# A hand-synchronised two-layer LoRA kernel (adapted linear layer, then gated MLP) in split float32r arithmetic, with dynamic per-engine loops over feature blocks

A Trainium2 kernel in raw Bass, reviewed for correctness before it was run.

## The reference

~~~python
import numpy as np
import jax
import jax.numpy as jnp
def _softmax(x, axis=-1):
    return jax.nn.softmax(x, axis=axis)
def _gelu(x):
    return jax.nn.gelu(x, approximate=True)
def _silu(x):
    return jax.nn.silu(x)
def _sigmoid(x):
    return jax.nn.sigmoid(x)
def _layernorm(x, axis=-1, eps=1e-05):
    m = jnp.mean(x, axis=axis, keepdims=True)
    v = jnp.var(x, axis=axis, keepdims=True)
    return (x - m) / jnp.sqrt(v + eps)
def _scatter_add(tgt, idx, src, axis=0):
    return tgt.at[idx].add(src)
def _segment_sum(src, seg, n):
    return jax.ops.segment_sum(src, seg, n)
kernel_name = 'mk_cond_resid_d2_seqx_r8_403dd4'
def setup_inputs(seed: int=0):
    np.random.seed(seed)
    _w = jnp.asarray
    def _rec_inputs():
        import jax
        import jax.numpy as jnp
        _rk = jax.random.key(seed)
        x = -0.000125 + 0.9999 * jax.random.normal(jax.random.fold_in(_rk, 1), (8, 128, 512), jnp.float32)
        _lenS = 128 - jax.random.randint(jax.random.fold_in(_rk, 7), (8,), 0, max(1, 128 // 4) + 1, jnp.int32)
        _lenS2 = 128 - jax.random.randint(jax.random.fold_in(_rk, 8), (8,), 0, max(1, 128 // 4) + 1, jnp.int32)
        itok_B_0_23 = jax.random.randint(jax.random.fold_in(_rk, 11), (8,), 0, 24, jnp.int32)
        itok_B_2_6 = jax.random.randint(jax.random.fold_in(_rk, 12), (8,), 2, 7, jnp.int32)
        return (x, itok_B_0_23, itok_B_2_6)
    x, itok_B_0_23, itok_B_2_6 = _rec_inputs()
    def _L0_cond_setup():
        import jax, jax.numpy as jnp
        import numpy as np
        R = 16
        ALPHA = 32
        SCALING = ALPHA / R
        SLOTS = 32
        IN_F = 512
        OUT_F = 512
        B, T = (8, 128)
        key = jax.random.key(seed)
        k1, k2, k3, k4, k5, k6 = jax.random.split(key, 6)
        x = jax.random.normal(k1, (B, T, IN_F), dtype=jnp.float32)
        adapter_mapping = jax.random.randint(k2, (B,), 0, SLOTS, dtype=jnp.int32)
        W = jax.random.normal(k3, (OUT_F, IN_F), dtype=jnp.float32) * 0.02
        b = jax.random.normal(k4, (OUT_F,), dtype=jnp.float32) * 0.02
        lora_As = jax.random.normal(k5, (SLOTS, IN_F, R), dtype=jnp.float32) * 0.02
        lora_Bs = jax.random.normal(k6, (SLOTS, R, OUT_F), dtype=jnp.float32) * 0.02
        return {'x': x, 'adapter_mapping': adapter_mapping, 'W': W, 'b': b, 'lora_As': lora_As, 'lora_Bs': lora_Bs}
    _L0_cond_all = _L0_cond_setup()
    _L0_cond_in = {k: v for k, v in _L0_cond_all.items() if k in ('W', 'b', 'lora_As', 'lora_Bs')}
    del _L0_cond_all
    def _L1_cond_setup():
        import jax, jax.numpy as jnp
        import numpy as np
        B, N, H, F = (4, 64, 512, 1376)
        L, R, RANK = (1, 16, 16)
        SCALE = 0.5
        key = jax.random.key(seed)
        ks = jax.random.split(key, 12)
        nrm = lambda k, shape, fan: jax.random.normal(k, shape, jnp.float32) * fan ** (-0.5)
        inp = {'x': jax.random.normal(ks[0], (B, N, H), jnp.float32), 'W_gate': nrm(ks[1], (F, H), H), 'W_up': nrm(ks[2], (F, H), H), 'W_down': nrm(ks[3], (H, F), F), 'A_gate': nrm(ks[4], (L, R, RANK, H), H), 'B_gate': nrm(ks[5], (L, R, F, RANK), RANK), 'A_up': nrm(ks[6], (L, R, RANK, H), H), 'B_up': nrm(ks[7], (L, R, F, RANK), RANK), 'A_down': nrm(ks[8], (L, R, RANK, F), F), 'B_down': nrm(ks[9], (L, R, H, RANK), RANK), 'lora_indices': jax.random.randint(ks[10], (B,), 0, R), 'layer_idx': 0}
        return inp
    _L1_cond_all = _L1_cond_setup()
    _L1_cond_in = {k: v for k, v in _L1_cond_all.items() if k in ('W_gate', 'W_up', 'W_down', 'A_gate', 'B_gate', 'A_up', 'B_up', 'A_down', 'B_down')}
    del _L1_cond_all
    return {'x': x, 'itok_B_0_23': itok_B_0_23, 'itok_B_2_6': itok_B_2_6, 'L0_cond_W': _L0_cond_in['W'], 'L0_cond_b': _L0_cond_in['b'], 'L0_cond_lora_As': _L0_cond_in['lora_As'], 'L0_cond_lora_Bs': _L0_cond_in['lora_Bs'], 'L1_cond_W_gate': _L1_cond_in['W_gate'], 'L1_cond_W_up': _L1_cond_in['W_up'], 'L1_cond_W_down': _L1_cond_in['W_down'], 'L1_cond_A_gate': _L1_cond_in['A_gate'], 'L1_cond_B_gate': _L1_cond_in['B_gate'], 'L1_cond_A_up': _L1_cond_in['A_up'], 'L1_cond_B_up': _L1_cond_in['B_up'], 'L1_cond_A_down': _L1_cond_in['A_down'], 'L1_cond_B_down': _L1_cond_in['B_down']}
def reference(x, itok_B_0_23, itok_B_2_6, L0_cond_W, L0_cond_b, L0_cond_lora_As, L0_cond_lora_Bs, L1_cond_W_gate, L1_cond_W_up, L1_cond_W_down, L1_cond_A_gate, L1_cond_B_gate, L1_cond_A_up, L1_cond_B_up, L1_cond_A_down, L1_cond_B_down):
    import jax
    import jax.numpy as jnp
    def _L0_cond_ref(x, adapter_mapping, W, b, lora_As, lora_Bs):
        import jax, jax.numpy as jnp
        import numpy as np
        R = 16
        ALPHA = 32
        SCALING = ALPHA / R
        SLOTS = 32
        IN_F = 512
        OUT_F = 512
        B, T = (8, 128)
        base_out = jnp.einsum('bti,oi->bto', x, W) + b
        A = lora_As[adapter_mapping]
        Bm = lora_Bs[adapter_mapping]
        lora_h = jnp.einsum('bti,bir->btr', x, A)
        lora_out = jnp.einsum('btr,bro->bto', lora_h, Bm)
        return base_out + lora_out * SCALING
    def _L1_cond_ref(x, W_gate, W_up, W_down, A_gate, B_gate, A_up, B_up, A_down, B_down, lora_indices, layer_idx):
        import jax, jax.numpy as jnp
        import numpy as np
        B, N, H, F = (4, 64, 512, 1376)
        L, R, RANK = (1, 16, 16)
        SCALE = 0.5
        def lora_add(base, inp, A, B):
            Ab = A[layer_idx][lora_indices]
            Bb = B[layer_idx][lora_indices]
            t = jnp.einsum('bri,bni->bnr', Ab, inp)
            return base + jnp.einsum('bor,bnr->bno', Bb, t) * SCALE
        gate = lora_add(jnp.einsum('bnh,fh->bnf', x, W_gate), x, A_gate, B_gate)
        up = lora_add(jnp.einsum('bnh,fh->bnf', x, W_up), x, A_up, B_up)
        act = jax.nn.silu(gate) * up
        down = lora_add(jnp.einsum('bnf,hf->bnh', act, W_down), act, A_down, B_down)
        return down
    x = x + _L0_cond_ref(x, itok_B_0_23, L0_cond_W, L0_cond_b, L0_cond_lora_As, L0_cond_lora_Bs)
    x = x + _L1_cond_ref(x, L1_cond_W_gate, L1_cond_W_up, L1_cond_W_down, L1_cond_A_gate, L1_cond_B_gate, L1_cond_A_up, L1_cond_B_up, L1_cond_A_down, L1_cond_B_down, itok_B_2_6, 0)
    return x
_drawn_inputs = setup_inputs
def setup_inputs(seed=0):
    import zlib
    import numpy as np
    out = dict(_drawn_inputs(seed))
    spreads = {}
    factors = {'L0_cond_b': 2.825}
    for name, (base, spread) in spreads.items():
        noise = np.random.default_rng([zlib.crc32(name.encode()), seed]).standard_normal(out[name].shape)
        drawn = base * np.exp(spread * noise) if base else spread * noise
        out[name] = jnp.asarray(drawn.astype(out[name].dtype))
    for name, factor in factors.items():
        out[name] = (out[name] * factor).astype(out[name].dtype)
    return out
~~~

## The kernel

A first version; none has passed the check yet.

The kernel computes x + L0(x), then adds a gated MLP whose gate, up and down projections carry per-sequence LoRA adapters. Every fp32 matmul operand is split into a rounded float32r high part and a remainder, and in the main products three float32r products stand in for one fp32 product. The four hi/lo cross terms of each LoRA B product are packed into the four partition quadrants of a single matmul. Five engines run their own instruction streams, double-buffering weights, LoRA rows and activations with counting semaphores and a credit of two, while the down projection's LoRA A sum stays open in PSUM across all blocks.

~~~python
from contextlib import ExitStack
import concourse.bass as bass
from concourse import mybir
P = 128
F32 = mybir.dt.float32
F32R = mybir.dt.float32r
I32 = mybir.dt.int32
ALU = mybir.AluOpType
ACT = mybir.ActivationFunctionType
SEQS, SEQ_LEN, H, F, RANK = 8, 128, 512, 1376, 16
SLOTS0, SLOTS1 = 32, 16
TOKENS = SEQS * SEQ_LEN
HALF = TOKENS // 2
PAIRS = SEQS // 2
PAIR = 2 * SEQ_LEN
KT = H // P
FT = -(-F // P)
F_LAST = F - (FT - 1) * P
BLOCK = 4
BLOCKS = (FT - 1) // BLOCK
TAIL = FT - BLOCKS * BLOCK
BW = 2 * P
STAGE_A = KT // 2
STAGE_F = STAGE_A + 1
STAGE_BF = KT // 2
STAGE_BD = STAGE_BF + FT
C_MASK0, C_MASK1, C_SB, C_LB, C_ST, C_LT = 0, PAIR, 2 * PAIR, 2 * PAIR + 1, 2 * PAIR + 2, 2 * PAIR + 3
C_COLS = 2 * PAIR + 4
CREDIT = 2
def build(nc, xT, idx0, idx1, w0T, bias, a0, b0, wgT, wuT, agu, bgu, wdT, ad, ad_last, bd, consts, outT):
    with ExitStack() as ctx:
        def sb(name, shape, dt=F32):
            return ctx.enter_context(nc.sbuf_tensor(name, shape, dt))
        def bank(name):
            return ctx.enter_context(nc.psum_tensor(name, [P, HALF], F32))
        def sem(name):
            return ctx.enter_context(nc.semaphore(name))
        b0_rows = nc.dram_tensor("b0_rows", (SEQS * RANK, H), F32, kind="Internal").ap()
        bgu_rows = nc.dram_tensor("bgu_rows", (SEQS * RANK, 2 * F), F32, kind="Internal").ap()
        bd_rows = nc.dram_tensor("bd_rows", (SEQS * RANK, H), F32, kind="Internal").ap()
        idx = sb("idx", [1, 2 * SEQS], I32)
        cst = sb("cst", [P, C_COLS])
        bias_sb = sb("bias_sb", [P, KT])
        x = sb("x", [P, KT, TOKENS])
        x1_hi = sb("x1_hi", [P, KT, TOKENS], F32R)
        x1_lo = sb("x1_lo", [P, KT, TOKENS], F32R)
        act_hi = sb("act_hi", [P, BLOCK, TOKENS], F32R)
        act_lo = sb("act_lo", [P, BLOCK, TOKENS], F32R)
        raw_w = sb("raw_w", [P, 2, 2, KT, P])
        w_hi = sb("w_hi", [P, 2, 2, KT, P], F32R)
        w_lo = sb("w_lo", [P, 2, 2, KT, P], F32R)
        raw_agu = sb("raw_agu", [P, SEQS, 2, KT, RANK])
        raw_b = sb("raw_b", [P, 2, PAIRS, 2, P])
        b_x = sb("b_x", [P, 2, PAIRS, 2, P], F32R)
        raw_d = sb("raw_d", [P, 2, BLOCK, P])
        wd_hi = sb("wd_hi", [P, 2, BLOCK, P], F32R)
        wd_lo = sb("wd_lo", [P, 2, BLOCK, P], F32R)
        raw_a = sb("raw_a", [P, SEQS, BLOCK, RANK])
        a_x = sb("a_x", [P, BLOCK, 2, 2, 4 * RANK], F32R)
        t_low = sb("t_low", [P, PAIR])
        t_sum = sb("t_sum", [P, PAIR])
        t_gu = sb("t_gu", [P, PAIR])
        zeros = sb("zeros", [P, HALF], F32R)
        t_rep = sb("t_rep", [P, 2, 2, PAIR])
        t_x = sb("t_x", [P, PAIRS, PAIR], F32R)
        tgu_x = sb("tgu_x", [P, PAIRS, 2, PAIR], F32R)
        sil = sb("sil", [P, 2, HALF])
        act = sb("act", [P, 2, HALF])
        t_bank = [bank("t_bank0"), bank("t_bank1")]
        d_bank = [bank("d_bank0"), bank("d_bank1")]
        gu_bank = [[bank(f"gu_bank{h}{o}") for o in range(2)] for h in range(2)]
        wide = [gu_bank[0][0], gu_bank[0][1], gu_bank[1][0], gu_bank[1][1]]
        l0_bank = wide + [d_bank[0], d_bank[1], wide[0], wide[1]]
        tail_bank = [d_bank[0], d_bank[1]] + wide + [d_bank[0], d_bank[1]]
        idx_in, cst_in = sem("idx_in"), sem("cst_in")
        x_in = [[sem(f"x_in{h}{k}") for k in range(KT)] for h in range(2)]
        w_in = [[sem(f"w_in{s}{o}") for o in range(2)] for s in range(2)]
        agu_in, a0_in, ad_in = sem("agu_in"), sem("a0_in"), sem("ad_in")
        b0_gathered, bgu_gathered, bd_gathered = sem("b0_gathered"), sem("bgu_gathered"), sem("bd_gathered")
        b_in = [sem("b_in0"), sem("b_in1")]
        d_in = [sem("d_in0"), sem("d_in1")]
        w_hi_ok, w_ok, w_free = sem("w_hi_ok"), sem("w_ok"), sem("w_free")
        w0_hi_ok, w0_ok = sem("w0_hi_ok"), sem("w0_ok")
        b_hi_ok, b_ok = sem("b_hi_ok"), sem("b_ok")
        d_hi_ok, d_ok, d_free = sem("d_hi_ok"), sem("d_ok"), sem("d_free")
        a_hi_ok, a_ok, a_free = sem("a_hi_ok"), sem("a_ok"), sem("a_free")
        x_hi_ok, x_lo_dve, x_lo_pool = sem("x_hi_ok"), sem("x_lo_dve"), sem("x_lo_pool")
        t_psum_ok, t_step, t_rep_ok, t_hi_ok, t_ok = (
            sem("t_psum_ok"), sem("t_step"), sem("t_rep_ok"), sem("t_hi_ok"), sem("t_ok"))
        l0_ok, x1_ok, x1_hi_ok, x1_lo_ok = sem("l0_ok"), sem("x1_ok"), sem("x1_hi_ok"), sem("x1_lo_ok")
        gate_ok, up_ok, silu_ok, act_ok = sem("gate_ok"), sem("up_ok"), sem("silu_ok"), sem("act_ok")
        act_hi_ok, act_lo_ok = sem("act_hi_ok"), sem("act_lo_ok")
        down_ok, added = sem("down_ok"), sem("added")
        zeros_ok, out_done = sem("zeros_ok"), sem("out_done")
        def cols(h):
            return slice(h * HALF, (h + 1) * HALF)
        def f32(ap):
            return ap.bitcast(F32)
        def w_in_count(s):
            return 16 * (s // 2 + 1 - (1 if s % 2 == STAGE_A % 2 else 0)) if s > STAGE_A else 16
        def f_in_count(b, j):
            return b * (16 * BLOCK // 2) + w_in_count(STAGE_F + j)
        def b_in_count(b, j):
            return b * (64 * BLOCK // 2) + 64 * ((STAGE_BF + j) // 2 + 1)
        def w_slot(j):
            return (STAGE_F + j) % 2
        def b_slot(j):
            return (STAGE_BF + j) % 2
        def agu_views(w, s):
            half, a, e = s // 4, s % 4 // 2, s % 2
            to = w[:, STAGE_A % 2, half, :, 64 * a:64 * a + 64].rearrange("p k (o e r) -> p k o e r", o=2, e=2)
            return to[:, :, :, e, :], raw_agu[:, s].rearrange("p o k r -> p k o r")
        def a_part(h, part):
            return a_x[:, :, h, part, :].rearrange("p k (s r) -> p k s r", s=SEQS // 2)
        def a_whole(h):
            return raw_a[:, h * SEQS // 2:(h + 1) * SEQS // 2].rearrange("p s k r -> p k s r")
        block = ctx.enter_context(nc.Block())
        @block.sync
        def _(sp):
            sp.dma_start(idx[:, 0:SEQS], idx0).then_inc(idx_in, 16)
            sp.dma_start(idx[:, SEQS:], idx1).then_inc(idx_in, 16)
            def load_w0(s):
                for o in range(2):
                    sp.dma_start(raw_w[:, s, o, :, :], w0T[2 * s + o]).then_inc(w_in[s][o], 16)
            def load_b(slot, rows, c0, width, done):
                for q in range(4):
                    src = rows[:, bass.ds(c0, width)].rearrange("(a p) f -> p a f", a=PAIRS)
                    dst = raw_b[32 * q:32 * q + 32, slot, :, :, :].rearrange("p a o f -> p a (o f)")
                    sp.dma_start(dst[:, :, 0:width], src).then_inc(done, 16)
            load_w0(0)
            sp.wait_ge(idx_in, 32)
            slot0 = [sp.value_load(idx[0:1, s:s + 1], min_val=0, max_val=SLOTS0 - 1) for s in range(SEQS)]
            for s in range(SEQS):
                sp.dma_start(b0_rows[s * RANK:(s + 1) * RANK, :],
                             b0[bass.ds(slot0[s], 1)].rearrange("a r f -> (a r) f")).then_inc(b0_gathered, 16)
            for s in range(SEQS):
                sp.dma_start(raw_a[:, s, :, :],
                             a0[bass.ds(slot0[s], 1)].rearrange("a p k r -> (a p) k r")).then_inc(a0_in, 16)
            load_w0(1)
            sp.wait_ge(b0_gathered, 16 * SEQS)
            load_b(0, b0_rows, 0, BW, b_in[0])
            load_b(1, b0_rows, BW, BW, b_in[1])
            slot1 = [sp.value_load(idx[0:1, SEQS + s:SEQS + s + 1], min_val=0, max_val=SLOTS1 - 1)
                     for s in range(SEQS)]
            for s in range(SEQS):
                sp.dma_start(raw_agu[:, s, :, :, :],
                             agu[bass.ds(slot1[s], 1)].rearrange("a p o k r -> (a p) o k r")).then_inc(agu_in, 16)
            for s in range(SEQS):
                sp.dma_start(bgu_rows[s * RANK:(s + 1) * RANK, :],
                             bgu[bass.ds(slot1[s], 1)].rearrange("a r f -> (a r) f")).then_inc(bgu_gathered, 16)
                sp.dma_start(bd_rows[s * RANK:(s + 1) * RANK, :],
                             bd[bass.ds(slot1[s], 1)].rearrange("a r f -> (a r) f")).then_inc(bd_gathered, 16)
            sp.wait_ge(bgu_gathered, 16 * SEQS)
            def load_f_tile(b, j):
                t = b * BLOCK + j
                last = j == TAIL - 1 and isinstance(b, int)
                width = F_LAST if last else P
                sp.wait_ge(w_ok, t + (STAGE_F - 1))
                for o, w in ((0, wgT), (1, wuT)):
                    src = w[:, bass.ds(t * P, width)].rearrange("(k p) f -> p k f", p=P)
                    sp.dma_start(raw_w[:, w_slot(j), o, :, 0:width], src).then_inc(w_in[w_slot(j)][o], 16)
                sp.wait_ge(b_ok, t + (STAGE_BF - 1))
                if not last:
                    load_b(b_slot(j), bgu_rows, t * BW, BW, b_in[b_slot(j)])
                else:
                    for q in range(4):
                        for o in range(2):
                            src = bgu_rows[:, t * BW + o * width:t * BW + (o + 1) * width]
                            sp.dma_start(raw_b[32 * q:32 * q + 32, b_slot(j), :, o, 0:width],
                                         src.rearrange("(a p) f -> p a f", a=PAIRS)).then_inc(b_in[b_slot(j)], 16)
            def load_down(b, tiles):
                tail = isinstance(b, int)
                sp.wait_ge(a_ok, b + 1)
                for s in range(SEQS):
                    whole = tiles - 1 if tail else tiles
                    src = ad[bass.ds(slot1[s], 1), :, bass.ds(b * BLOCK, whole), :]
                    sp.dma_start(raw_a[:, s, 0:whole, :], src.rearrange("a p k r -> (a p) k r")).then_inc(ad_in, 16)
                    if tail:
                        src = ad_last[bass.ds(slot1[s], 1)].rearrange("a p r -> (a p) r")
                        sp.dma_start(raw_a[0:F_LAST, s, whole, :], src).then_inc(ad_in, 16)
                for ht in range(KT):
                    sp.wait_ge(d_ok, b * KT + (ht + 1))
                    f0 = b * (BLOCK * P)
                    if not tail:
                        src = wdT[bass.ds(f0, tiles * P), ht * P:(ht + 1) * P].rearrange("(k p) f -> p k f", p=P)
                        sp.dma_start(raw_d[:, ht % 2, :, :], src).then_inc(d_in[ht % 2], 16)
                    else:
                        whole = tiles - 1
                        src = wdT[f0:f0 + whole * P, ht * P:(ht + 1) * P].rearrange("(k p) f -> p k f", p=P)
                        sp.dma_start(raw_d[:, ht % 2, 0:whole, :], src).then_inc(d_in[ht % 2], 16)
                        sp.dma_start(raw_d[0:F_LAST, ht % 2, whole, :],
                                     wdT[f0 + whole * P:F, ht * P:(ht + 1) * P]).then_inc(d_in[ht % 2], 16)
            with sp.Fori(0, BLOCKS) as b:
                for j in range(BLOCK):
                    load_f_tile(b, j)
                load_down(b, BLOCK)
            for j in range(TAIL):
                load_f_tile(BLOCKS, j)
            load_down(BLOCKS, TAIL)
            sp.wait_ge(bd_gathered, 16 * SEQS)
            for o in range(KT // 2):
                sp.wait_ge(b_ok, STAGE_BD + o - 1)
                load_b((STAGE_BD + o) % 2, bd_rows, o * BW, BW, b_in[(STAGE_BD + o) % 2])
            for ht in range(KT):
                for h in range(2):
                    sp.wait_ge(added, CREDIT + BLOCKS * 2 * KT + 2 * ht + h + 1)
                    sp.dma_start(outT[ht, :, cols(h)], x[:, ht, cols(h)]).then_inc(out_done, 16)
            sp.wait_ge(out_done, 16 * 2 * KT)
        @block.scalar
        def _(eng):
            eng.sem_inc(silu_ok, CREDIT)
            for k in range(KT):
                eng.dma_start(x[:, k, cols(0)], xT[0, k]).then_inc(x_in[0][k], 16)
            eng.dma_start(cst[:, :], consts).then_inc(cst_in, 16)
            eng.dma_start(bias_sb[:, :], bias).then_inc(cst_in, 16)
            for k in range(KT):
                eng.dma_start(x[:, k, cols(1)], xT[1, k]).then_inc(x_in[1][k], 16)
            def round_to(out, in_, scale=1.0):
                return eng.activation(out, in_, ACT.Copy, scale=scale)
            def x_hi(h, k):
                eng.wait_ge(x_in[h][k], 16)
                round_to(act_hi[:, k, cols(h)], x[:, k, cols(h)]).then_inc(x_hi_ok, 1)
            def w_hi_part(slot):
                round_to(w_hi[:, slot], raw_w[:, slot]).then_inc(w_hi_ok, 1)
            def b_hi_part(slot):
                round_to(b_x[:, slot], raw_b[:, slot], cst[:, C_SB:C_SB + 1]).then_inc(b_hi_ok, 1)
            def a_hi_part():
                for h in range(2):
                    last = round_to(a_part(h, 0), a_whole(h))
                last.then_inc(a_hi_ok, 1)
            def t_hi_part(n, out, in_):
                eng.wait_ge(t_rep_ok, n)
                round_to(out, in_, cst[:, C_ST:C_ST + 1]).then_inc(t_hi_ok, 1)
            def x1_hi_part(h, ot):
                eng.wait_ge(x1_ok, h * KT + ot + 1)
                round_to(x1_hi[:, ot, cols(h)], x[:, ot, cols(h)]).then_inc(x1_hi_ok, 1)
            eng.wait_ge(w_in[0][0], 16)
            round_to(w_hi[:, 0, 0], raw_w[:, 0, 0]).then_inc(w0_hi_ok, 1)
            for k in range(KT):
                x_hi(0, k)
            eng.wait_ge(w_in[0][1], 16)
            round_to(w_hi[:, 0, 1], raw_w[:, 0, 1]).then_inc(w_hi_ok, 1)
            eng.wait_ge(a0_in, 16 * SEQS)
            a_hi_part()
            eng.wait_ge(w_in[1][0], 16)
            eng.wait_ge(w_in[1][1], 16)
            w_hi_part(1)
            for k in range(KT):
                x_hi(1, k)
            eng.wait_ge(cst_in, 32)
            for s in range(2):
                eng.wait_ge(b_in[s], 64)
                b_hi_part(s)
            for h in range(2):
                t_hi_part(h + 1, t_x[:, 2 * h:2 * h + 2, :], t_rep[:, 0])
                for ot in range(2):
                    x1_hi_part(0, 2 * h + ot)
            x1_hi_part(1, 0)
            x1_hi_part(1, 1)
            eng.wait_ge(agu_in, 16 * SEQS)
            eng.wait_ge(w_free, 1)
            for s in range(SEQS):
                dst, src = agu_views(w_hi, s)
                last = round_to(dst, src)
            last.then_inc(w_hi_ok, 1)
            x1_hi_part(1, 2)
            x1_hi_part(1, 3)
            def w_f_hi(b, j):
                for o in range(2):
                    eng.wait_ge(w_in[w_slot(j)][o], f_in_count(b, j))
                eng.wait_ge(w_free, b * BLOCK + (STAGE_F + j - 1))
                w_hi_part(w_slot(j))
            def b_f_hi(b, j, more=0):
                eng.wait_ge(b_in[b_slot(j)], b_in_count(b, j) + more)
                if j > 0:
                    eng.wait_ge(up_ok, b * (2 * BLOCK) + (2 * j - 2))
                b_hi_part(b_slot(j))
            def a_d_hi(b, landed):
                eng.wait_ge(ad_in, landed)
                eng.wait_ge(a_free, b)
                a_hi_part()
            def d_hi_part(b, ht, landed):
                eng.wait_ge(d_in[ht % 2], landed)
                if ht >= 2 and isinstance(b, int):
                    eng.wait_ge(d_free, ht - 1)
                elif ht >= 2:
                    eng.wait_ge(down_ok, b * (2 * KT) + (2 * ht - 2))
                round_to(wd_hi[:, ht % 2], raw_d[:, ht % 2]).then_inc(d_hi_ok, 1)
            def gate_tile(b, j, rows):
                for h in range(2):
                    n = 2 * (b * BLOCK + j) + h
                    eng.wait_ge(gate_ok, n + 1)
                    eng.wait_ge(act_ok, n + 1)
                    eng.activation(sil[0:rows, h], gu_bank[h][0][0:rows], ACT.Silu).then_inc(silu_ok, 1)
                for h in range(2):
                    n = 2 * (b * BLOCK + j) + h
                    eng.wait_ge(act_ok, CREDIT + n + 1)
                    round_to(act_hi[0:rows, j, cols(h)], act[0:rows, h]).then_inc(act_hi_ok, 1)
            w_f_hi(0, 0)
            b_f_hi(0, 0)
            for h in range(2):
                t_hi_part(3 + h, tgu_x[:, 2 * h:2 * h + 2, :, :],
                          t_rep[:, :, :, :].rearrange("p o a t -> p a o t"))
            with eng.Fori(0, BLOCKS) as b:
                for j in range(BLOCK):
                    if j + 1 < BLOCK:
                        w_f_hi(b, j + 1)
                        b_f_hi(b, j + 1)
                    if j == 2:
                        a_d_hi(b, 16 * SEQS * (b + 1))
                    if j == 3:
                        for ht in range(2):
                            d_hi_part(b, ht, 32 * b + 16)
                    gate_tile(b, j, P)
                w_f_hi(b, BLOCK)
                b_f_hi(b, BLOCK)
                for ht in range(2, KT):
                    d_hi_part(b, ht, 32 * b + 32)
            d_base = 32 * BLOCKS
            for j in range(TAIL):
                if j + 1 < TAIL:
                    w_f_hi(BLOCKS, j + 1)
                    b_f_hi(BLOCKS, j + 1, 64 if j + 1 == TAIL - 1 else 0)
                if j == 1:
                    a_d_hi(BLOCKS, 16 * SEQS * (BLOCKS + 2))
                    d_hi_part(BLOCKS, 0, d_base + 32)
                if j == 2:
                    d_hi_part(BLOCKS, 1, d_base + 32)
                gate_tile(BLOCKS, j, P if j + 1 < TAIL else F_LAST)
            for o in range(KT // 2):
                b_f_hi(BLOCKS, TAIL + o, 64 if (STAGE_BD + o) % 2 == b_slot(TAIL - 1) else 0)
            for h in range(2):
                t_hi_part(5 + h, t_x[:, 2 * h:2 * h + 2, :], t_rep[:, 0])
            for ht in range(2, KT):
                d_hi_part(BLOCKS, ht, d_base + 64)
        @block.vector
        def _(eng):
            eng.sem_inc(act_ok, CREDIT)
            eng.sem_inc(d_ok, CREDIT)
            eng.sem_inc(added, CREDIT)
            def minus(out, whole, hi):
                return eng.tensor_tensor(out, whole, f32(hi), ALU.subtract)
            def x_lo(n, k):
                eng.wait_ge(x_hi_ok, n)
                minus(act_lo[:, k, cols(0)], x[:, k, cols(0)], act_hi[:, k, cols(0)]).then_inc(x_lo_dve, 1)
            def w_lo_part(n, slot):
                eng.wait_ge(w_hi_ok, n)
                minus(w_lo[:, slot], raw_w[:, slot], w_hi[:, slot]).then_inc(w_ok, 1)
            def b_lo_part(n, slot):
                eng.wait_ge(b_hi_ok, n)
                eng.scalar_tensor_tensor(out=b_x[:, slot].rearrange("p a o f -> p (a o f)"),
                                         in0=raw_b[:, slot].rearrange("p a o f -> p (a o f)"),
                                         scalar=cst[:, C_LB:C_LB + 1],
                                         in1=f32(b_x[:, slot].rearrange("p a o f -> p (a o f)")),
                                         op0=ALU.mult, op1=ALU.add).then_inc(b_ok, 1)
            def a_lo_part(n):
                eng.wait_ge(a_hi_ok, n)
                for h in range(2):
                    last = minus(a_part(h, 1), a_whole(h), a_part(h, 0))
                last.then_inc(a_ok, 1)
            steps = [0]
            def step(op):
                op.then_inc(t_step, 1)
                steps[0] += 1
            def all_steps():
                eng.wait_ge(t_step, steps[0])
            def t_summed(n, h, mask):
                eng.wait_ge(t_psum_ok, n)
                ps = t_bank[h]
                for a in range(2):
                    row, col = slice(32 * a, 32 * a + 32), slice(a * PAIR, (a + 1) * PAIR)
                    step(eng.tensor_copy(t_low[row, :], ps[64 + 32 * a:96 + 32 * a, col]))
                all_steps()
                for a in range(2):
                    row, col = slice(32 * a, 32 * a + 32), slice(a * PAIR, (a + 1) * PAIR)
                    step(eng.tensor_tensor(t_sum[row, :], ps[row, col], t_low[row, :], ALU.add))
                all_steps()
                for a in range(2):
                    row = slice(32 * a, 32 * a + 32)
                    for q in range(4):
                        last = eng.tensor_tensor(t_rep[32 * q:32 * q + 32, 0, a, :], t_sum[row, :],
                                                 cst[row, mask:mask + PAIR], ALU.mult)
                last.then_inc(t_rep_ok, 1)
            def t_gate_up(n, h):
                eng.wait_ge(t_psum_ok, n)
                for a in range(2):
                    col = slice(a * PAIR, (a + 1) * PAIR)
                    row = slice(64 * a, 64 * a + 64)
                    step(eng.tensor_tensor(t_gu[row, :], d_bank[h][row, col], cst[row, C_MASK1:C_MASK1 + PAIR],
                                           ALU.mult))
                all_steps()
                for a in range(2):
                    for o in range(2):
                        from_row = slice(64 * a + 32 * o, 64 * a + 32 * o + 32)
                        for q in range(4):
                            last = eng.tensor_copy(t_rep[32 * q:32 * q + 32, o, a, :], t_gu[from_row, :])
                last.then_inc(t_rep_ok, 1)
            def t_lo_part(n, out, in_):
                eng.wait_ge(t_hi_ok, n)
                eng.scalar_tensor_tensor(out=out, in0=in_, scalar=cst[:, C_LT:C_LT + 1], in1=f32(out),
                                         op0=ALU.mult, op1=ALU.add).then_inc(t_ok, 1)
            def t_lo_of_half(n, h):
                t_lo_part(n, t_x[:, 2 * h:2 * h + 2, :].rearrange("p a t -> p (a t)"),
                          t_rep[:, 0].rearrange("p a t -> p (a t)"))
            def x1_part(h, ot):
                eng.wait_ge(l0_ok, h * KT + ot + 1)
                eng.scalar_tensor_tensor(out=x[:, ot, cols(h)], in0=l0_bank[h * KT + ot][:, :],
                                         scalar=bias_sb[:, ot:ot + 1], in1=x[:, ot, cols(h)],
                                         op0=ALU.add, op1=ALU.add).then_inc(x1_ok, 1)
            eng.wait_ge(w0_hi_ok, 1)
            minus(w_lo[:, 0, 0], raw_w[:, 0, 0], w_hi[:, 0, 0]).then_inc(w0_ok, 1)
            x_lo(1, 0)
            x_lo(3, 2)
            eng.wait_ge(w_hi_ok, 1)
            minus(w_lo[:, 0, 1], raw_w[:, 0, 1], w_hi[:, 0, 1]).then_inc(w_ok, 1)
            a_lo_part(1)
            w_lo_part(2, 1)
            b_lo_part(1, 0)
            b_lo_part(2, 1)
            for h in range(2):
                t_summed(h + 1, h, C_MASK0)
                t_lo_of_half(h + 1, h)
                for ot in range(2):
                    x1_part(0, 2 * h + ot)
            x1_part(1, 0)
            x1_part(1, 1)
            eng.wait_ge(w_hi_ok, STAGE_A + 1)
            for s in range(SEQS):
                hi, src = agu_views(w_hi, s)
                dst, _ = agu_views(w_lo, s)
                last = minus(dst, src, hi)
            last.then_inc(w_ok, 1)
            x1_part(1, 2)
            x1_part(1, 3)
            def w_f_lo(b, j):
                w_lo_part(b * BLOCK + (STAGE_F + j + 1), w_slot(j))
            def b_f_lo(b, j):
                b_lo_part(b * BLOCK + (STAGE_BF + j + 1), b_slot(j))
            def d_lo_part(b, ht):
                eng.wait_ge(d_hi_ok, b * KT + (ht + 1))
                minus(wd_lo[:, ht % 2], raw_d[:, ht % 2], wd_hi[:, ht % 2]).then_inc(d_ok, 1)
            def up_tile(b, j, rows):
                for h in range(2):
                    n = 2 * (b * BLOCK + j) + h
                    eng.wait_ge(up_ok, n + 1)
                    eng.wait_ge(silu_ok, CREDIT + n + 1)
                    eng.wait_ge(act_lo_ok, n + 1)
                    eng.tensor_tensor(act[0:rows, h], gu_bank[h][1][0:rows], sil[0:rows, h],
                                      ALU.mult).then_inc(act_ok, 1)
            def add_down(b, ht, banks):
                for h in range(2):
                    eng.wait_ge(down_ok, b * (2 * KT) + (2 * ht + h + 1))
                    eng.tensor_tensor(x[:, ht, cols(h)], banks[h][:, :], x[:, ht, cols(h)],
                                      ALU.add).then_inc(added, 1)
            w_f_lo(0, 0)
            b_f_lo(0, 0)
            for h in range(2):
                t_gate_up(3 + h, h)
                for a in range(2):
                    eng.wait_ge(t_hi_ok, 3 + h)
                    last = eng.scalar_tensor_tensor(
                        out=tgu_x[:, 2 * h + a, :, :], in0=t_rep[:, :, a, :], scalar=cst[:, C_LT:C_LT + 1],
                        in1=f32(tgu_x[:, 2 * h + a, :, :]), op0=ALU.mult, op1=ALU.add)
                last.then_inc(t_ok, 1)
            with eng.Fori(0, BLOCKS) as b:
                for j in range(BLOCK):
                    if j + 1 < BLOCK:
                        w_f_lo(b, j + 1)
                        b_f_lo(b, j + 1)
                    if j == 2:
                        a_lo_part(b + 2)
                    if j == 3:
                        d_lo_part(b, 0)
                        d_lo_part(b, 1)
                    up_tile(b, j, P)
                w_f_lo(b, BLOCK)
                b_f_lo(b, BLOCK)
                for ht in range(KT):
                    add_down(b, ht, d_bank)
                    if ht + 2 < KT:
                        d_lo_part(b, ht + 2)
            for j in range(TAIL):
                if j + 1 < TAIL:
                    w_f_lo(BLOCKS, j + 1)
                    b_f_lo(BLOCKS, j + 1)
                if j == 1:
                    a_lo_part(BLOCKS + 2)
                    d_lo_part(BLOCKS, 0)
                if j == 2:
                    d_lo_part(BLOCKS, 1)
                up_tile(BLOCKS, j, P if j + 1 < TAIL else F_LAST)
            for o in range(KT // 2):
                b_f_lo(BLOCKS, TAIL + o)
            for h in range(2):
                t_summed(5 + h, h, C_MASK1)
                t_lo_of_half(5 + h, h)
            for ht in range(KT):
                if ht < 2:
                    d_lo_part(BLOCKS, ht + 2)
                add_down(BLOCKS, ht, tail_bank[2 * ht:2 * ht + 2])
        @block.gpsimd
        def _(eng):
            eng.sem_inc(act_lo_ok, CREDIT)
            eng.memset(f32(zeros[:, :]), 0.0).then_inc(zeros_ok, 1)
            def minus(out, whole, hi):
                return eng.tensor_tensor(out, whole, f32(hi), ALU.subtract)
            for h, k in [(0, 1), (0, 3)] + [(1, k) for k in range(KT)]:
                eng.wait_ge(x_hi_ok, h * KT + k + 1)
                minus(act_lo[:, k, cols(h)], x[:, k, cols(h)], act_hi[:, k, cols(h)]).then_inc(x_lo_pool, 1)
            for h in range(2):
                for ot in range(KT):
                    eng.wait_ge(x1_hi_ok, h * KT + ot + 1)
                    minus(x1_lo[:, ot, cols(h)], x[:, ot, cols(h)], x1_hi[:, ot, cols(h)]).then_inc(x1_lo_ok, 1)
            def act_lo_tile(b, j, rows):
                for h in range(2):
                    eng.wait_ge(act_hi_ok, 2 * (b * BLOCK + j) + h + 1)
                    minus(act_lo[0:rows, j, cols(h)], act[0:rows, h],
                          act_hi[0:rows, j, cols(h)]).then_inc(act_lo_ok, 1)
            with eng.Fori(0, BLOCKS) as b:
                for j in range(BLOCK):
                    act_lo_tile(b, j, P)
            for j in range(TAIL):
                act_lo_tile(BLOCKS, j, P if j + 1 < TAIL else F_LAST)
        @block.tensor
        def _(eng):
            def split_product(out, hi, lo, in_hi, in_lo, start, stop=False):
                eng.matmul(out, hi, in_hi, start=start, stop=False)
                eng.matmul(out, hi, in_lo, start=False, stop=False)
                return eng.matmul(out, lo, in_hi, start=False, stop=stop)
            def wide_sum(out, slot, o, in_hi, in_lo, h, stop=False):
                for k in range(KT):
                    last = split_product(out, w_hi[:, slot, o, k, :], w_lo[:, slot, o, k, :],
                                         in_hi[:, k, cols(h)], in_lo[:, k, cols(h)], k == 0,
                                         stop and k == KT - 1)
                return last
            def lora(out, slot, o, t, h):
                for a in range(2):
                    last = eng.matmul(out[:, a * PAIR:(a + 1) * PAIR], b_x[:, slot, 2 * h + a, o, :],
                                      t[:, 2 * h + a, :], start=False, stop=a == 1)
                return last
            def l0_main(h, ot):
                return wide_sum(l0_bank[h * KT + ot][:, :], ot // 2, ot % 2, act_hi, act_lo, h)
            def project(out, h, n_k, start, first, k_rows=P, stop=True):
                for k in range(n_k):
                    if first is not None:
                        eng.wait_ge(act_lo_ok, first + 2 * k)
                    rows = slice(0, k_rows if k == n_k - 1 else P)
                    for v in (act_hi, act_lo):
                        last = eng.matmul(out, a_x[rows, k, h, :, :].rearrange("p v c -> p (v c)"),
                                          v[rows, k, cols(h)], start=start and k == 0 and v is act_hi,
                                          stop=stop and k == n_k - 1 and v is act_lo)
                return last
            def l0_lora(h, ot):
                return lora(l0_bank[h * KT + ot], ot // 2, ot % 2, t_x, h).then_inc(l0_ok, 1)
            eng.wait_ge(w0_ok, 1)
            for k in range(KT):
                if k % 2 == 0:
                    eng.wait_ge(x_lo_dve, k // 2 + 1)
                else:
                    eng.wait_ge(x_lo_pool, k // 2 + 1)
                split_product(l0_bank[0][:, :], w_hi[:, 0, 0, k, :], w_lo[:, 0, 0, k, :],
                              act_hi[:, k, cols(0)], act_lo[:, k, cols(0)], k == 0)
            eng.wait_ge(a_ok, 1)
            project(t_bank[0][:, :], 0, KT, True, None).then_inc(t_psum_ok, 1)
            eng.wait_ge(w_ok, 1)
            l0_main(0, 1)
            eng.wait_ge(w_ok, 2)
            l0_main(0, 2)
            eng.wait_ge(t_ok, 1)
            eng.wait_ge(b_ok, 1)
            l0_lora(0, 0)
            l0_lora(0, 1)
            eng.wait_ge(x_lo_pool, 2 + KT)
            project(t_bank[1][:, :], 1, KT, True, None).then_inc(t_psum_ok, 1)
            l0_main(0, 3)
            eng.wait_ge(b_ok, 2)
            l0_lora(0, 2)
            l0_lora(0, 3)
            for ot in range(KT):
                if ot >= 2:
                    eng.wait_ge(x1_ok, ot - 1)
                last = l0_main(1, ot)
                if ot % 2:
                    last.then_inc(w_free, 1)
                if ot == 0:
                    eng.wait_ge(t_ok, 2)
                l0_lora(1, ot)
            for h in range(2):
                eng.wait_ge(x1_ok, KT + h + 1)
                eng.wait_ge(x1_lo_ok, (h + 1) * KT)
                if h == 0:
                    eng.wait_ge(w_ok, STAGE_A + 1)
                last = wide_sum(d_bank[h][:, :], STAGE_A % 2, h, x1_hi, x1_lo, h, stop=True)
                last.then_inc(t_psum_ok, 1)
            eng.wait_ge(zeros_ok, 1)
            for h in range(2):
                eng.matmul(t_bank[h][:, :], zeros[:, 0:P], zeros[:, :], start=True, stop=False)
            def f_tile(b, j, last_tile=False):
                width = F_LAST if last_tile else P
                t = b * BLOCK + j
                ws, bs = w_slot(j), b_slot(j)
                eng.wait_ge(w_ok, t + (STAGE_F + 1))
                for h in range(2):
                    n = 2 * t + h
                    for o in range(2):
                        eng.wait_ge((silu_ok, act_ok)[o], n + 1)
                        for k in range(KT):
                            last = split_product(gu_bank[h][o][0:width, :], w_hi[:, ws, o, k, 0:width],
                                                 w_lo[:, ws, o, k, 0:width], x1_hi[:, k, cols(h)],
                                                 x1_lo[:, k, cols(h)], k == 0)
                    if h == 1:
                        last.then_inc(w_free, 1)
                    else:
                        eng.wait_ge(b_ok, t + (STAGE_BF + 1))
                    eng.wait_ge(t_ok, 3 + h)
                    for o in range(2):
                        for a in range(2):
                            last = eng.matmul(gu_bank[h][o][0:width, a * PAIR:(a + 1) * PAIR],
                                              b_x[:, bs, 2 * h + a, o, 0:width], tgu_x[:, 2 * h + a, o, :],
                                              start=False, stop=a == 1)
                        last.then_inc((gate_ok, up_ok)[o], 1)
            def down_sum(out, ht, h, n_k, k_rows=P, stop=True):
                for k in range(n_k):
                    rows = slice(0, k_rows if k == n_k - 1 else P)
                    last = split_product(out, wd_hi[rows, ht % 2, k, :], wd_lo[rows, ht % 2, k, :],
                                         act_hi[rows, k, cols(h)], act_lo[rows, k, cols(h)], k == 0,
                                         stop and k == n_k - 1)
                return last
            with eng.Fori(0, BLOCKS) as b:
                for j in range(BLOCK):
                    f_tile(b, j)
                eng.wait_ge(a_ok, b + 2)
                for h in range(2):
                    last = project(t_bank[h][:, :], h, BLOCK, False, b * (2 * BLOCK) + (CREDIT + h + 1),
                                   stop=False)
                last.then_inc(a_free, 1)
                for ht in range(KT):
                    eng.wait_ge(d_ok, b * KT + (CREDIT + ht + 1))
                    for h in range(2):
                        eng.wait_ge(added, b * (2 * KT) + (2 * ht + h + 1))
                        down_sum(d_bank[h][:, :], ht, h, BLOCK).then_inc(down_ok, 1)
            for j in range(TAIL):
                f_tile(BLOCKS, j, j == TAIL - 1)
            eng.wait_ge(a_ok, BLOCKS + 2)
            for h in range(2):
                project(t_bank[h][:, :], h, TAIL, False, BLOCKS * 2 * BLOCK + CREDIT + h + 1,
                        F_LAST).then_inc(t_psum_ok, 1)
            def down_lora(n):
                ht, h = n // 2, n % 2
                if n < 2:
                    eng.wait_ge(t_ok, 5 + n)
                eng.wait_ge(b_ok, STAGE_BD + ht // 2 + 1)
                lora(tail_bank[n], (STAGE_BD + ht // 2) % 2, ht % 2, t_x, h).then_inc(down_ok, 1)
            LAG = 3
            for n in range(2 * KT + LAG):
                if n < 2 * KT:
                    ht, h = n // 2, n % 2
                    eng.wait_ge(d_ok, BLOCKS * KT + CREDIT + ht + 1)
                    if n < 2:
                        eng.wait_ge(added, BLOCKS * 2 * KT + n + 1)
                    elif n >= 6:
                        eng.wait_ge(added, BLOCKS * 2 * KT + CREDIT + n - 5)
                    last = down_sum(tail_bank[n][:, :], ht, h, TAIL, F_LAST, stop=False)
                    if h == 1:
                        last.then_inc(d_free, 1)
                if n >= LAG:
                    down_lora(n - LAG)
def kernel(x, itok_B_0_23, itok_B_2_6, L0_cond_W, L0_cond_b, L0_cond_lora_As, L0_cond_lora_Bs, L1_cond_W_gate,
           L1_cond_W_up, L1_cond_W_down, L1_cond_A_gate, L1_cond_B_gate, L1_cond_A_up, L1_cond_B_up,
           L1_cond_A_down, L1_cond_B_down):
    import numpy as np
    import concourse.bacc as bacc
    from concourse.bass_utils import run_bass_kernel_spmd
    def tiles(a):
        return a.reshape(a.shape[0], -1, P, a.shape[-1]).transpose(0, 2, 1, 3)
    p, t = np.arange(P), np.arange(PAIR)
    same = (p[:, None] % 32 // RANK == t[None, :] // SEQ_LEN).astype(np.float32)
    b_low, t_low = (p // 32 % 2).astype(np.float32), (p // 64).astype(np.float32)
    consts = np.concatenate([same * 2.0, same * 0.5, np.stack([1 - 2 * b_low, b_low, 1 - 2 * t_low, t_low], 1)],
                            axis=1).astype(np.float32)
    whole = (FT - 1) * P
    b_gate, b_up = (a[0].transpose(0, 2, 1) for a in (L1_cond_B_gate, L1_cond_B_up))
    b_gu = np.stack([b_gate[:, :, :whole].reshape(SLOTS1, RANK, FT - 1, P),
                     b_up[:, :, :whole].reshape(SLOTS1, RANK, FT - 1, P)], axis=3)
    b_last = np.stack([b_gate[:, :, whole:], b_up[:, :, whole:]], axis=2)
    arrays = {
        "xT": x.reshape(2, HALF, KT, P).transpose(0, 2, 3, 1),
        "idx0": itok_B_0_23.reshape(1, SEQS),
        "idx1": itok_B_2_6.reshape(1, SEQS),
        "w0T": L0_cond_W.reshape(KT, P, KT, P).transpose(0, 3, 2, 1),
        "bias": L0_cond_b.reshape(KT, P).T,
        "a0": tiles(L0_cond_lora_As),
        "b0": L0_cond_lora_Bs,
        "wgT": L1_cond_W_gate.T,
        "wuT": L1_cond_W_up.T,
        "agu": np.stack([tiles(a[0].transpose(0, 2, 1)) for a in (L1_cond_A_gate, L1_cond_A_up)], axis=2),
        "bgu": np.concatenate([b_gu.reshape(SLOTS1, RANK, -1),
                               b_last.reshape(SLOTS1, RANK, -1)], axis=2),
        "wdT": L1_cond_W_down.T,
        "ad": tiles(L1_cond_A_down[0].transpose(0, 2, 1)[:, :whole]),
        "ad_last": L1_cond_A_down[0].transpose(0, 2, 1)[:, whole:],
        "bd": L1_cond_B_down[0].transpose(0, 2, 1),
        "consts": consts,
    }
    arrays = {name: np.ascontiguousarray(a) for name, a in arrays.items()}
    nc = bacc.Bacc("TRN2", target_bir_lowering=False, num_devices=1)
    ins = {name: nc.dram_tensor(name, a.shape, mybir.dt.from_np(a.dtype), kind="ExternalInput").ap()
           for name, a in arrays.items()}
    outT = nc.dram_tensor("outT", (KT, P, TOKENS), F32, kind="ExternalOutput").ap()
    build(nc, outT=outT, **ins)
    result = run_bass_kernel_spmd(nc, [arrays], core_ids=[0])
    return result.results[0]["outT"].reshape(H, TOKENS).T.reshape(SEQS, SEQ_LEN, H)
~~~

## The check

The check is the build for the chip, then a run in the instruction-level simulator with its race detector on. The run must end, and the outputs must be finite and agree with the reference within bounds. The ways it can end:

A. it passes
B. a data race: two accesses to the same memory (SBUF, PSUM or DRAM) that nothing orders, a PSUM bank conflict among them
C. a semaphore race: a wait that different increments can meet, or an increment or clear that is not ordered with a wait and can change what the wait sees
D. deadlock or hang: instructions wait on each other for ever, whether the build finds the cycle, the simulator stops, or the run times out
E. NaN or inf turns up in an output or on the way
F. wrong values: finite, but they differ from the reference by more than the check allows
G. a read of memory that was never written or still holds another tile's data, or an access out of bounds
H. the build refuses the kernel: no space, an operand or instruction that the hardware rules do not allow, or a check of the builder such as low-precision accumulation
I. the chip stops the program with an error

## The review, before the run

**Space.** SBUF use is about 173 KiB per partition. PSUM is exactly eight one-bank tensors. About 60 semaphores are used.

**DMA counts.**
- `w_in_count` gives 32, 32, 48, 48, 64 for stages 3 to 7. This matches the real loads, because stage 2 loads no `raw_w`, and each block adds 32.
- For `b_in`, the last feature tile issues eight DMAs instead of four. `more=64` gives 512 for stage 12. Stage 13 needs 448 and stage 14 needs 576, and both match.
- `ad_in` ends at 128+128+256 = 512 = `16 * SEQS * (BLOCKS + 2)`.
- `d_in` reaches 96, then 128, in the tail.
- A later DMA on any reused semaphore is issued only after the earlier wait has been consumed, through `w_ok`, `b_ok`, `d_ok` or `a_ok`. No partial count can satisfy a wait.

**Weight slots.**
- `raw_w` for tile t waits for `w_ok >= t+2`, so stage t+1 is finished.
- `w_free` is not incremented after the gate/up A stage, so `b * BLOCK + (STAGE_F + j - 1)` waits for the main products of tile t-1 rather than t-2.
- That is stricter than needed. Those products need silu and act of tile t-2, the prepared weights and B rows of tile t-1 and, where tile t-1 opens a later block, scalar and vector work of the previous block. All of these precede the wait in scalar and vector order, so it costs time but makes no cycle.

**Credits.**
- With two credits, `silu_ok`/`act_ok >= n+1` means operation n-2 is done, so the same `gu_bank` half is free.
- `added >= n+1` does the same for `d_bank`.
- `act_lo_ok >= n+1` protects `act`, and `act_ok >= n+1` protects `sil`.

**Reuse across blocks.** `act_hi` of block b+1 is written after a `gate_ok` that PE raises only after all `down_sum` matmuls of block b. `wd_hi` slots 0 and 1 are safe the same way. Later slots wait on `down_ok`, or on `d_free` in the tail.

**PSUM reuse.**
- L0's second use of `wide[0]` and `wide[1]` waits on `x1_ok >= ot - 1`.
- `d_bank` is rewritten for the A projection after `x1_ok >= KT + h + 1`.
- Tail use of the `gu_bank` tensors is covered by `project`, which waits for tile 10's `act_lo_ok`.
- `tail_bank[6]` and `tail_bank[7]` wait for tail adds 0 and 1.
- `t_bank` is zeroed only after `t_summed` has read it.

**Same-engine dependencies.** `t_low`, `t_sum` and `t_gu` are separated by `all_steps()`. `t_rep` is rewritten only after `t_hi_ok`. Adds into `x` are ordered through PE's `added` wait.

**Tail deadlock.** `down_lora(0)` and `down_lora(1)` run at n=3 and n=4. Before them PE needs only d stages prepared ahead of `add_down(BLOCKS, 0)`. `d_lo_part` for ht=3 then follows those adds, before PE's n=6. No cycle was found.

**Indices and numerics.**
- The B quadrants are hi, lo, hi, lo and the t quadrants are hi, hi, lo, lo, so all four cross terms appear.
- The masks scale by 2.0 and 0.5. The `agu_views` column order matches the `64a+32o+16e+r` rows in `t_gate_up`.
- The 96-row last tile uses `F_LAST` in outputs and contractions. Unused columns hold older finite data.

**Operand rules.** The two SBUF inputs of each vector operation start on the same partition, which the Trainium skill's "VectorE: DVE Perf Modes" page says the back end requires for `tensor_tensor` and `scalar_tensor_tensor`. GpSimd never touches PSUM.

**Least trusted.** `eng.memset(f32(zeros[:, :]), 0.0)` fills an operand of a float32r matmul through a float32 view. Every other float32r operand is written with float32r output. If the build requires float32r matmul operands to come from rounding writers, this one line would be refused. Zero itself is exact, so values are not at risk. Register-valued waits and `activation` Copy with a pointer scale carry smaller build risk.

Chances: A 0.49, B 0.07, C 0.03, D 0.05, E 0.01, F 0.04, G 0.02, H 0.28, I 0.01.

Forecast: A

## The result

The version passed the check.

## Why

The pass shows that the build accepted the kernel, no race was reported, the run ended and the outputs agreed. The reasons below come from the code, and every slip named here is not run.

**DMA counts.** `w_in_count` subtracts one round on slot 0, because stage 2 fills `w_hi` from `raw_agu` and loads no `raw_w`. Stage 4 therefore waits for 32, which two loads deliver. Without the subtraction it would wait for 48, while the stage 6 load waits for `w_ok` of stage 4, so the kernel would hang.

The last feature tile is B stage 12 and issues eight `raw_b` DMAs instead of four. The extra 64 makes its wait 512 and that of stage 14 576. Without it, stage 12 could read before all eight had landed, and stage 14's wait of 512 would already be met by stage 12's loads.

**Credits.** `eng.sem_inc(added, CREDIT)` with PE's wait for `b * (2 * KT) + (2 * ht + h + 1)` means that add n-2, the previous reader of the same `d_bank`, is finished. `silu_ok`, `act_ok`, `act_lo_ok` and `d_ok` follow the same rule. One credit more would let a bank or buffer be rewritten while still being read.

**The open sum in `t_bank`.** The `project` call in the loop body uses `start=False` on every trip. For this sum each bank is opened once, by the `zeros` matmul with `start=True`. The Trainium skill's "PSUM — Partial Sum Buffer" page says that a `first_mm` matmul clears the written bits of its whole bank on the quadrants it writes. A start flag on that call would thus have dropped the earlier blocks' sum. While the sum is open no other matmul writes `t_bank`, so none disturbs this one.

**LoRA quadrants.** The scale column `1 - 2 * t_low` writes hi into quadrants 0 and 1 and minus hi into 2 and 3. The vector step then adds `t_low` times t, leaving hi, hi, lo, lo. B gets hi, lo, hi, lo the same way, so one matmul sums all four products.

**Tail order.** With `LAG = 3`, `down_lora(0)` and `down_lora(1)` are issued at n = 3 and n = 4. At n = 6 PE waits for the fourth d stage. The vector engine prepares that stage after `add_down(BLOCKS, 0, ...)`, which needs both of those LoRA products. Both come before n = 6 in PE's order. With a lag of 5, `down_lora(1)` would come after the n = 6 wait and the cycle would close.

**Same-engine steps.** `all_steps()` counts with a Python list, which stays right only because `t_summed` and `t_gate_up` are called outside the `Fori` loops.

**DRAM staging.** `b0_rows`, `bgu_rows` and `bd_rows` are read only after full waits such as `sp.wait_ge(bgu_gathered, 16 * SEQS)`.

The build accepted the `zeros` memset through a float32 view. No run with a part left out is shown, so the pass does not say which waits are strictly needed, nor how much numerical margin remains.

## On a chip

The simulator pass leaves open the real float32r rounding and the timing, neither of which anything above shows. Several groups put one increment on their last instruction, as `last.then_inc(t_rep_ok, 1)` does; the Trainium skill's "TensorE: Matmul & The Clock Gate" page says that matmuls complete in program order, which supports this for the tensor engine. Of VectorE and ScalarE it says that their queues are strict FIFO, but it does not state that the last instruction's completion covers the earlier ones, so that is open too; the kernel was not run on a chip.

## The review in hindsight

The forecast was right. Counting with real numbers decided it: the `w_in` sequence 32, 32, 48, 48, 64, the `b_in` values 512, 448 and 576, the meaning of two credits, and the tail order that rules out a cycle between PE and the vector engine. It also noticed that `w_free` lacks an increment after the gate/up A stage, and traced that this makes the wait stricter without closing a cycle.

Two places were left unworked. The three DRAM staging tensors are written by one set of DMAs and read by another, and the review never names the `b0_gathered`, `bgu_gathered` and `bd_gathered` waits that order them. The review also says when `t_bank` is zeroed, but not why a sum left open over a dynamic loop stays correct, which rests on the `start=False` calls and on no other group starting in `t_bank` while the sum is open.

The 0.28 on a build refusal rested mainly on the memset of `zeros` through a float32 view. That was a fair doubt about a rule nothing above states, and the build did not refuse this memset.

## What to carry to other kernels

In a hand-synchronised kernel with dynamic loops, write out each semaphore's value per stage, and look first at the irregular stages: one that loads nothing, one that issues more DMAs, one that skips an increment. Where products lag behind their main sums, find the first wait that depends on a lagged product and check that the product is issued before it. For a PSUM sum kept open over loop trips, check what opens it before the loop (here one matmul with `start=True`), that its own matmuls inside the loop carry no start flag, and that no other group starts in the same bank and quadrants while it is open.
